# A change to a kernel

A Trainium2 kernel in raw Bass. Each change is traced through the code before it is run; then its result is given, and at the end why.

## The inputs

From the reference program:

~~~python
kernel_name = 'mk_gnn_resnorm_d1_gnn_r8_827ac8'
_drawn_inputs = setup_inputs
def setup_inputs(seed: int=0):
    np.random.seed(seed)
    _w = jnp.asarray
    def _rec_inputs():
        import jax
        import jax.numpy as jnp
        _gk = jax.random.key(seed)
        x = -0.000202 + 1 * jax.random.normal(jax.random.fold_in(_gk, 1), (12500, 64), jnp.float32)
        src = jax.random.randint(jax.random.fold_in(_gk, 2), (200000,), 0, 12500, jnp.int32)
        dst = jnp.minimum((12500 * jax.random.uniform(jax.random.fold_in(_gk, 3), (200000,)) ** 2.0).astype(jnp.int32), 99999)
        _o = jnp.argsort(dst, stable=True)
        src = src[_o]
        dst = dst[_o]
        edge_attr_41 = -0.000138925 + 0.999911 * jax.random.normal(jax.random.fold_in(_gk, 12), (200000, 41), jnp.float32)
        return (x, src, dst, edge_attr_41)
    x, src, dst, edge_attr_41 = _rec_inputs()
    def _L0_gnn_setup():
        import jax, jax.numpy as jnp
        import numpy as np
        N_NODES = 12500
        N_EDGES = 150000
        NODE_F = 64
        EDGE_F = 41
        EPS = 1e-05
        def _bn(x, gamma, beta):
            m = x.mean(axis=0)
            v = x.var(axis=0)
            return gamma * (x - m) * jax.lax.rsqrt(v + EPS) + beta
        key = jax.random.key(seed)
        ks = jax.random.split(key, 12)
        cat = 2 * NODE_F + EDGE_F
        return {'node_feats': jax.random.normal(ks[0], (N_NODES, NODE_F), dtype=jnp.float32), 'edge_feats': jax.random.normal(ks[1], (N_EDGES, EDGE_F), dtype=jnp.float32), 'src': jax.random.randint(ks[2], (N_EDGES,), 0, N_NODES, dtype=jnp.int32), 'dst': jax.random.randint(ks[3], (N_EDGES,), 0, N_NODES, dtype=jnp.int32), 'W1': jax.random.normal(ks[4], (NODE_F, cat), dtype=jnp.float32) / np.sqrt(cat), 'b1': jnp.zeros((NODE_F,), dtype=jnp.float32), 'W2': jax.random.normal(ks[5], (NODE_F, cat), dtype=jnp.float32) / np.sqrt(cat), 'b2': jnp.zeros((NODE_F,), dtype=jnp.float32), 'g1': jnp.ones((NODE_F,), dtype=jnp.float32), 'bt1': jnp.zeros((NODE_F,), dtype=jnp.float32), 'g2': jnp.ones((NODE_F,), dtype=jnp.float32), 'bt2': jnp.zeros((NODE_F,), dtype=jnp.float32), 'g3': jnp.ones((NODE_F,), dtype=jnp.float32), 'bt3': jnp.zeros((NODE_F,), dtype=jnp.float32)}
    _L0_gnn_all = _L0_gnn_setup()
    _L0_gnn_in = {k: v for k, v in _L0_gnn_all.items() if k in ('W1', 'b1', 'W2', 'b2', 'g1', 'bt1', 'g2', 'bt2', 'g3', 'bt3')}
    del _L0_gnn_all
    return {'x': x, 'src': src, 'dst': dst, 'edge_attr_41': edge_attr_41, 'L0_gnn_W1': _L0_gnn_in['W1'], 'L0_gnn_b1': _L0_gnn_in['b1'], 'L0_gnn_W2': _L0_gnn_in['W2'], 'L0_gnn_b2': _L0_gnn_in['b2'], 'L0_gnn_g1': _L0_gnn_in['g1'], 'L0_gnn_bt1': _L0_gnn_in['bt1'], 'L0_gnn_g2': _L0_gnn_in['g2'], 'L0_gnn_bt2': _L0_gnn_in['bt2'], 'L0_gnn_g3': _L0_gnn_in['g3'], 'L0_gnn_bt3': _L0_gnn_in['bt3']}
def setup_inputs(seed=0):
    import zlib
    import numpy as np
    out = dict(_drawn_inputs(seed))
    spreads = {'L0_gnn_b1': (0.0, 2.0),
     'L0_gnn_b2': (0.0, 0.1),
     'L0_gnn_g1': (1.0, 0.6),
     'L0_gnn_bt1': (0.0, 0.8),
     'L0_gnn_g2': (1.0, 0.6),
     'L0_gnn_bt2': (0.0, 2.0),
     'L0_gnn_g3': (1.0, 0.2),
     'L0_gnn_bt3': (0.0, 0.1)}
    factors = {}
    for name, (base, spread) in spreads.items():
        noise = np.random.default_rng([zlib.crc32(name.encode()), seed]).standard_normal(out[name].shape)
        drawn = base * np.exp(spread * noise) if base else spread * noise
        out[name] = jnp.asarray(drawn.astype(out[name].dtype))
    for name, factor in factors.items():
        out[name] = (out[name] * factor).astype(out[name].dtype)
    return out
~~~

## The kernel

This version passes the check below. Parts that the changes do not touch are left out, as marked.

~~~python
import numpy as np
import concourse.bass as bass
from concourse import mybir
from contextlib import ExitStack
F32 = mybir.dt.float32
I32 = mybir.dt.int32
ALU = mybir.AluOpType
ACT = mybir.ActivationFunctionType
AX = mybir.AxisListType
N_NODES, N_EDGES, F, EDGE_F = 12500, 200000, 64, 41
EPS = 1e-5
P = 128
HALF = 512
TILES = HALF // P
GROUPS = N_EDGES // (2 * HALF)
CHUNK = 3
CHUNKS = GROUPS // CHUNK
T_HALF = (N_EDGES - GROUPS * 2 * HALF) // 2
T_P = 80
T_TILES = T_HALF // T_P
HALVES = 2 * GROUPS + 2
MAIN = GROUPS * 2 * HALF
NODE_TILES = -(-N_NODES // P)
N_PAD = NODE_TILES * P
WIN = 84
WINDOWS = -(-N_NODES // WIN)
PAIRS = 7
# ... lines 28 to 37 stand in the diff
class Halves:
    def __init__(self, half, tile):
        self.half, self.tile, self.tiles = half, tile, half // tile
FULL, RAGGED = Halves(HALF, P), Halves(T_HALF, T_P)
def after(eng, sem, count):
    if isinstance(count, int) and count <= 0:
        return
    eng.wait_ge(sem, count)
def rounds(eng, total, slots, body):
    for s in range(slots):
        body(s, s, 0)
    turns = total // slots
# ... lines 50 to 56 left out
        self.c, self.slot, self.turn = c, slot, turn
        ragged = isinstance(c, int) and c == CHUNKS
        self.size, self.groups = (RAGGED, 1) if ragged else (FULL, CHUNK)
    def cols(self, buf):
        return buf[:] if self.size is FULL else buf[:, 0, 0:self.size.half]
def pipeline(eng, slots, lag, body):
# ... lines 63 to 69 left out
    turns = CHUNKS // slots
# ... lines 71 to 77 left out
def build(nc, xt, x_low, x_high, hand_src, x_nodes, src_t, src_r, dst_t, dst_r, dst_h, dst_hr, e_main, e_ragged,
          x, w_dst, w_src, w_edges, b1, g1, bt1, g2, bt2, g3, bt3, out):
    ctx = ExitStack()
    with ctx:
        def dram(name, shape, dt=F32):
# ... lines 83 to 85 left out
        dst_f = dram("dst_f", [1, N_EDGES])
# ... lines 87 to 92 left out
        def keep(name, shape, dt=F32):
            return ctx.enter_context(nc.sbuf_tensor(name, shape, dt))
        def sem(name):
            return ctx.enter_context(nc.semaphore(name))
# ... lines 97 to 115 left out
        bumps = sem("bumps")
        agg = keep("agg", [P, N_PAD])
        C_SLOTS = 12
        chunks = ctx.enter_context(ExitStack())
        s_all = chunks.enter_context(nc.sbuf_tensor("s_all", [P, C_SLOTS, CHUNK, HALF], F32))
# ... lines 121 to 123 left out
        stage = ExitStack()
        with stage:
            def sb(name, shape, dt=F32):
                return stage.enter_context(nc.sbuf_tensor(name, shape, dt))
            S = SLOTS
            src_idx = sb("src_idx", [P, GROUPS, 2 * TILES], I32)
# ... lines 130 to 154 stand in the diff
            q_out = blocks[BLOCKS:]
            p_all = s_all[:, 7:].rearrange("p s k w -> p (s k w)")
            p_out = [p_all[:, n * PAIRS * P:(n + 1) * PAIRS * P].rearrange("p (b w) -> p b w", b=PAIRS) for n in range(BLOCKS)]
            dst_hi = s_all[0:D_ROWS, 0:2].rearrange("p s k w -> p (s k) w")[:, 0:D_HALVES].bitcast(I32)
            dst_hf = s_all[0:D_ROWS, 2:4].rearrange("p s k w -> p (s k) w")[:, 0:D_HALVES]
# ... lines 160 to 163 left out
            dst_rrf = sb("dst_rrf", [2, 1, T_HALF])
            low = sb("low", [D_ROWS, 3, D_HALVES])
            low_r = sb("low_r", [2, 3, 1])
            low_i = sb("low_i", [D_ROWS, D_HALVES], I32)
            low_ri = sb("low_ri", [2, 1], I32)
# ... lines 169 to 179 stand in the diff
            iota_ps = q_ps[1][:].rearrange("p b w -> p (b w)")[:, 0:WIN]
            tiles_in, tiles_cast, places_made, iota_set, near_made = (
                sem(n) for n in ("tiles_in", "tiles_cast", "places_made", "iota_set", "near_made"))
            near_stored = [sem(f"near_stored{s}") for s in range(S)]
            src_in, dst_in, w_in, w_in2 = sem("src_in"), sem("dst_in"), sem("w_in"), sem("w_in2")
# ... lines 185 to 206 stand in the diff
            summary = stats[:, COUNTED - 1, 3:6]
            late_stats = stats[:].rearrange("p g k -> p (g k)")[:, COUNTED * 6 - 3:]
            summed_up = sem("summed_up")
            class Turns:
                def __init__(self, first, stop, by_hand, before):
                    self.first, self.stop, self.by_hand, self.before = first, stop, by_hand, before
                def tiles_by_dma(self, s, size=FULL):
# ... lines 214 to 239 left out
            def _(sp):
# ... lines 241 to 243 left out
                sp.dma_start(w_q[:], w_dst).then_inc(w_in, 16)
                sp.dma_start(w_rows[:], w_src).then_inc(w_in, 16)
                sp.dma_start(b1_all[:], b1.partition_broadcast(P)).then_inc(w_in, 16)
                for n in range(BLOCKS):
                    sp.dma_start(x_in[n], xt[n]).then_inc(x_loaded[n], 16)
# ... lines 249 to 255 stand in the diff
                sp.wait_ge(dst_cast, 2)
                sp.dma_start(dst_f[:, 0:MAIN].rearrange("a (p w) -> (a p) w", p=D_ROWS),
                             dst_hf.rearrange("p h w -> p (h w)")).then_inc(bases_out, 16)
                sp.dma_start(dst_f[:, MAIN:].rearrange("a (p w) -> (a p) w", p=2), dst_rrf[:, 0, :]).then_inc(bases_out, 16)
# ... lines 260 to 267 left out
                sp.dma_start(base_all[:], base_f.rearrange("a h -> (a h)").partition_broadcast(P)).then_inc(bases_in, 16)
# ... lines 269 to 272 left out
                    sp.wait_ge(by_dve, HAND_DONE)
                    sp.wait_ge(by_act, HAND_DONE)
                    sp.dma_start(early[n] if n < EARLY else s_in[n - EARLY], chunk_of(c)).then_inc(z_ahead, 16)
                def store_near(g, s):
# ... lines 277 to 282 stand in the diff
                        sp.wait_ge(places_made, 2)
                    w = N_PAD // PIECES
                    for table, x_t in ((low_table, x_low), (high_table, x_high)):
                        sp.dma_start(table[:, n * w:(n + 1) * w], x_t[:, n * w:(n + 1) * w]).then_inc(tables_in, 16)
                def load_hand(s, turn):
# ... lines 288 to 290 left out
                    sp.dma_start(hand_idx[s][:], hand_src[bass.ds(turn, 1), s]).then_inc(hand_loaded[s], 16)
                def load(g, s, size, general, hand_turn=None):
                    if isinstance(g, int) and FETCH_AT <= g < FETCH_AT + EARLY + C_SLOTS:
                        fetch_ahead(g - FETCH_AT)
                    if isinstance(g, int) and S <= g < S + PIECES // 2:
                        load_tables(2 * (g - S))
                        load_tables(2 * (g - S) + 1)
# ... lines 298 to 311 stand in the diff
                            sp.dma_start(q_in[s][:, h, :], q_table[bass.ds(base, WIN), :]).then_inc(q_loaded[s], 16)
                    else:
                        with sp.Fori(0, WINDOWS) as w:
# ... lines 315 to 320 stand in the diff
                        for s in range(S):
                            load(i * S + s, s, FULL, general, i)
# ... lines 323 to 328 stand in the diff
                        sp.wait_ge(near_stored[s], 16 * (-(-(GROUPS - s) // S)))
                    sp.wait_ge(z_ahead, 16 * (EARLY + C_SLOTS))
                sp.wait_ge(q_stored, 16 * BLOCKS)
                sp.wait_ge(flag_set, 1)
                spread = sp.value_load(flag[:], min_val=0, max_val=1)
# ... lines 334 to 339 left out
            def _(gp):
                def gather(g, s, size, table, tiles):
                    gp.wait_ge(idx_ready, g + 1)
                    after(gp, z_ready, g - S + 1)
                    gp.sem_inc(bumps, 1)
                    for t in range(tiles):
                        for h in range(2):
                            j = h * size.tiles + t
                            gp.indirect_dma_start(out=rows[s][0:size.tile, t, h, :], out_offset=None, in_=table,
                                                  in_offset=bass.IndirectOffsetOnAxis(ap=idx[s][0:size.tile, j:j + 1], axis=0)
# ... lines 350 to 356 stand in the diff
                for n, (t, off) in enumerate(((ident, 0), (fold, 0), (fold, -F), (fold, F))):
                    gp.wait_ge(masks, 2 + n)
                    gp.affine_select(out=t[:], in_=t[:], compare_op=ALU.not_equal, fill=1.0, base=off,
                                     pattern=[[-1, P]], channel_multiplier=1).then_inc(masks, 1)
                for g in range(S):
                    gather(g, g, FULL, x, TILES)
                gp.wait_ge(p_stored, 16 * BLOCKS)
# ... lines 364 to 371 left out
            def _(pe):
                pe.wait_ge(w_in, 48)
                for n in range(BLOCKS):
                    pe.wait_ge(x_loaded[n], 16)
                    for i, part in enumerate(PARTS_OF_BLOCK):
                        after(pe, q_biased, 2 * n + i - 1)
                        for b in range(part.start, part.stop):
                            mm = pe.matmul(q_ps[i][:, b - part.start, :], x_in[n][:, b, :], w_q[:], start=True, stop=True)
                        mm.then_inc(projected, 1)
                        after(pe, p_copied, 2 * n + i - 1)
                        for b in range(part.start, part.stop):
# ... lines 383 to 414 stand in the diff
                    eye = ident[0:size.tile, 0:size.tile]
                    if isinstance(g, int) and g < S:
                        after(pe, xg_ready, g - 1)
                        for t in range(size.tiles):
                            mm = pe.transpose(xg_ps[s % 2][:, t * size.tile:(t + 1) * size.tile], edges(t), eye)
                        mm.then_inc(turned, 1)
                        pe.wait_ge(xg_ready, g + 1)
                        mm = pe.matmul(z_ps[s % 2][:, 0:w], w_rows[:], xg[s % 2][:, 0:w], start=False, stop=True)
                    else:
                        by_dma = turns.tiles_by_dma(s, size)
                        for t in range(by_dma):
                            mm = pe.matmul(z_ps[s % 2][:, t * size.tile:(t + 1) * size.tile], edges(t), eye, start=False, stop=(t == size.tiles - 1))
                        if by_dma < size.tiles:
                            pe.wait_ge(by_dve, turns.part(s, turn) + S)
                            pe.wait_ge(by_act, turns.part(s, turn) + S)
                            mm = pe.matmul(z_ps[s % 2][:, by_dma * P:], w_rows[:], xh[:], start=False, stop=True)
                    mm.then_inc(z_ready, 1)
# ... lines 432 to 441 left out
                with pe.Else():
                    pe.sem_inc(win_used, 1)
                    all_groups(True)
            @blk.scalar
            def _(act):
                q_view, p_view = (table.rearrange("(p n b) f -> n p (b f)", p=P, b=2 * PAIRS) for table in (q_table, p_table))
                for n in range(BLOCKS):
                    for i, part in enumerate(PARTS_OF_BLOCK):
                        act.wait_ge(p_projected, 2 * n + i + 1)
                        act.activation(p_out[n][:, part, :], p_ps[i][:, 0:part.stop - part.start, :], ACT.Copy).then_inc(p_copied, 1)
                    act.wait_ge(p_copied, 2 * n + 2)
                    act.dma_start(p_view[n], p_out[n].rearrange("p b f -> p (b f)")).then_inc(p_stored, 16)
                    act.wait_ge(q_biased, 2 * n + 2)
                    act.dma_start(q_view[n], q_out[n].rearrange("p b f -> p (b f)")).then_inc(q_stored, 16)
                def copy_rows(g, s, size):
                    act.wait_ge(turned, g + 1)
                    after(act, z_ready, g - 1)
                    act.activation(xg[s % 2][:, 0:size.half], xg_ps[s % 2][:, 0:size.half], ACT.Copy).then_inc(xg_ready, 1)
                def copy_z(g, s, turn, size):
# ... lines 461 to 463 left out
                    act.activation(z_sb[s][:, 0:size.half], z_ps[s % 2][:, 0:size.half], ACT.Copy).then_inc(z_copied, 1)
                    act.wait_ge(z_copied, g + 1)
                    to = edge_mem[bass.ds(g, 1)].rearrange("a p w -> (a p) w") if size is FULL else edge_mem_r
                    act.dma_start(to, z_sb[s][:, 0:size.half]).then_inc(z_stored[s], 16)
                def gather_by_hand(s, turn):
# ... lines 469 to 478 stand in the diff
                def rows_and_z(g, s, turn, turns, size):
                    if isinstance(g, int) and g < S:
                        copy_rows(g, s, size)
                    if turns.by_hand:
                        gather_by_hand(s, turn)
                    copy_z(g, s, turn, size)
                act.sem_inc(by_act, S)
# ... lines 486 to 490 left out
                for s in range(S):
                    act.wait_ge(z_stored[s], 16 * (GROUPS // S + (s <= R_SLOT)))
# ... lines 493 to 496 left out
            def _(v):
                def indices(g, s):
                    v.tensor_copy(idx[s][:], src_idx[:, bass.ds(g, 1), :].rearrange("p a j -> p (a j)")).then_inc(idx_ready, 1)
# ... lines 500 to 510 left out
                for lo in (low, low_r):
                    v.tensor_scalar(lo[:, 0, :], lo[:, 0, :], float(N_PAD - WIN), None, ALU.min).then_inc(prep, 1)
# ... lines 513 to 517 left out
                v.sem_inc(lows, 1)
                for n in range(BLOCKS):
                    for i, part in enumerate(PARTS_OF_BLOCK):
                        pairs = part.stop - part.start
                        v.wait_ge(projected, 2 * n + i + 1)
                        v.tensor_tensor(q_out[n][:, part, :].rearrange("p b (h f) -> p (b h) f", f=F),
# ... lines 524 to 530 stand in the diff
                v.tensor_scalar(beyond[:], farthest[:], float(WIN), None, ALU.is_ge).then_inc(prep, 1)
                v.wait_ge(prep, 13)
                v.tensor_copy(flag[:], beyond[:]).then_inc(flag_set, 1)
                v.tensor_copy(iota_ps, iota_row[:]).then_inc(iota_set, 1)
# ... lines 535 to 546 left out
                def near_of(g, s, turn):
                    shape = [P, TILES, WIN]
                    after(v, near_stored[s], 16 * turn)
                    v.tensor_tensor(near_one[s][:], iota_ps.rearrange("p (a n) -> p a n", a=1).broadcast_to(shape),
                                    rel[:, bass.ds(g, 1), 0:TILES].rearrange("p a (t n) -> p (a t) n", n=1).broadcast_to(shape),
                                    ALU.is_equal).then_inc(near_made, 1)
# ... lines 553 to 580 stand in the diff
                        v.sem_inc(hot_ready, 1)
                    if hand_turn is not None:
                        gather_by_hand(s, hand_turn)
                    if more:
                        v.wait_ge(z_ready, g + 1)
                        indices(g + S, s)
                    v.wait_ge(z_copied, g + 1)
# ... lines 588 to 594 stand in the diff
                    v.wait_ge(z_counted, COUNTED)
                    v.bn_aggr(tmp[:, 10:12], stats[:, 0:COUNTED, :]).then_inc(summed_up, 1)
                    v.wait_ge(summed_up, 1)
                    v.tensor_scalar(summary[:, 0:1], tmp[:, 10:11], 0.0, float(COUNTED * HALF), ALU.mult, ALU.add).then_inc(summed_up, 1)
# ... lines 599 to 614 stand in the diff
                with v.Else():
                    all_groups(True)
                v.nop()
        stage = ExitStack()
        with stage:
            def sb(name, shape, dt=F32):
                return stage.enter_context(nc.sbuf_tensor(name, shape, dt))
# ... lines 622 to 625 left out
            z_loaded = [sem(f"z_loaded{s}") for s in range(S)]
            r_loaded, gated, s_counted = sem("r_loaded"), sem("gated"), sem("s_counted")
            aggr, paired, rooted, bn2_steps = sem("aggr2"), sem("paired2"), sem("rooted2"), sem("bn2_steps")
# ... lines 629 to 631 left out
            ones_set, high_steps, high_set, highs = (sem(n) for n in ("ones_set", "high_steps", "high_set", "highs"))
# ... lines 633 to 643 left out
            def _(sp):
# ... lines 645 to 652 left out
            def _(act):
# ... lines 654 to 665 left out
            def _(gp):
                gp.memset(ones_col[:], 1.0).then_inc(ones_set, 1)
                gp.wait_ge(s_counted, EARLY)
                gp.memset(agg[:], 0.0)
            @blk.vector
            def _(v):
                for n in range(EARLY):
                    v.wait_ge(gated, n + 1)
                    for k in range(CHUNK):
                        ins = v.bn_stats(stats[:, (C_SLOTS + n) * CHUNK + k, :], early[n][:, k, :])
                    ins.then_inc(s_counted, 1)
                def count(n, c, s, turn):
                    v.wait_ge(gated, EARLY + n + 1)
                    for k in range(CHUNK):
                        ins = v.bn_stats(stats[:, bass.ds(c * CHUNK + k, 1), :].rearrange("p a k -> p (a k)"), s_in[s][:, k, :])
                    ins.then_inc(s_counted, 1)
# ... lines 682 to 686 left out
                v.tensor_tensor(high[:, 0:1], bn2[:, 0:1], bn2[:, 1:2], ALU.add).then_inc(high_steps, 1)
# ... lines 688 to 692 left out
                v.tensor_tensor(high_count[:], pair_ps[0:1, 2:3], beyond[:], ALU.add).then_inc(high_steps, 1)
# ... lines 694 to 700 left out
            def _(pe):
# ... lines 702 to 705 left out
        stage = ExitStack()
        with stage:
            def sb(name, shape, dt=F32):
                return stage.enter_context(nc.sbuf_tensor(name, shape, dt))
            H, BATCH = 6, 6
# ... lines 711 to 716 left out
            near_loaded = [sem(f"near_loaded{s}") for s in range(2)]
# ... lines 718 to 720 left out
            sum_ps = [stage.enter_context(nc.psum_tensor(f"sum_ps{s}", [P, 512], F32)) for s in range(CHUNK)]
            iota_ps = stage.enter_context(nc.psum_tensor("iota_ps", [P, 512], F32))
            iota_set = sem("iota_set3")
            z_loaded = [sem(f"z_loaded3{s}") for s in range(S)]
            gated = sem("gated3")
            cleared, raised, capped, logged, lined, maxed, h_ready = (
                sem(n) for n in ("cleared", "raised", "capped", "logged", "lined", "maxed", "h_ready"))
            h_turned, rows_ready, near_ready, summed, rel_made, win_near, win_summed, win_added = (
                sem(n) for n in ("h_turned", "rows_ready", "near_ready", "summed", "rel_made", "win_near", "win_summed", "win_added"))
# ... lines 730 to 742 left out
            def _(sp):
# ... lines 744 to 755 left out
            def _(act):
# ... lines 757 to 781 left out
            def _(gp):
# ... lines 783 to 789 left out
            def _(pe):
                def window_sums(m, k, hots):
                    n = m.size
                    for t in range(n.tiles):
                        for h in range(2):
                            mm = pe.matmul(sum_ps[k][h * F:(h + 1) * F, 0:WIN], h_rows[m.slot % 2][0:n.tile, k, t, h * F:(h + 1) * F],
                                           hots[0:n.tile, h * n.tiles + t, :], start=(t == 0), stop=(t == n.tiles - 1))
                    return mm
                def step(back, general):
                    if m := back(2):
                        pe.wait_ge(h_ready, m.c + 1)
                        for k in range(m.groups):
                            after(pe, rows_ready, m.c * CHUNK + k - 3)
                            for t in range(m.size.tiles):
                                mm = pe.transpose(turn_of(m, k)[0:m.size.tile, t, :], h_buf[m.slot % H][:, k, t * m.size.tile:(t + 1) * m.size.tile], ident[:])
# ... lines 805 to 825 left out
            def _(v):
                def equal(hots, places):
                    shape = list(hots.shape)
# ... lines 829 to 837 left out
                def add(m, k, h, base):
# ... lines 839 to 857 left out
                def bases_of(m):
                    row = base_c[:, m.c, 0:2 * m.groups]
                    _, bases = nc.values_load_multi_w_load_instructions(
                        row, engines=[mybir.EngineType.DVE], min_val=0, max_val=N_PAD - WIN,
                        skip_runtime_bounds_check_because="the bases are clipped to this range where they are made")
                    return bases
                def all_plain():
# ... lines 865 to 867 left out
                    for t in range(CHUNKS + 4):
                        rows, sums, hots = item(t - 2), item(t - 3), item(t - 1)
# ... lines 870 to 916 left out
        stage = ExitStack()
        with stage:
            def sb(name, shape, dt=F32):
                return stage.enter_context(nc.sbuf_tensor(name, shape, dt))
# ... lines 921 to 938 left out
            y_ps = [stage.enter_context(nc.psum_tensor(f"y_ps{s}", [P, 512], F32)) for s in range(S)]
# ... lines 940 to 952 left out
            def _(sp):
# ... lines 954 to 959 left out
            def _(gp):
# ... lines 961 to 983 left out
            def _(pe):
                for n in range(N):
                    after(pe, f_counted, n - S + 1)
                    after(pe, f_copied, n - S + 1)
                    for h in range(2):
                        mm = pe.matmul(y_ps[n % S][h * F:(h + 1) * F, 0:width(n)], fold[:, 0:F],
                                       agg[:, h * N_HALF + PARTS[n].start:h * N_HALF + PARTS[n].stop], start=True, stop=True)
                    mm.then_inc(folded, 1)
# ... lines 992 to 1010 left out
            def _(act):
# ... lines 1012 to 1035 left out
            def _(v):
# ... lines 1037 to 1046 left out
                for n in range(N):
                    part = refine[n % V][:, 0:width(n)]
                    v.wait_ge(inv_squared, n + 1)
                    v.scalar_tensor_tensor(part, var_ps[n % V][:, 0:width(n)], eps[:], part, ALU.add, ALU.mult).then_inc(multiplied, 1)
                    v.scalar_tensor_tensor(y[:, PARTS[n]], y_ps[n % S][:, 0:width(n)], shift[:], inv_dev[n % S][:, 0:width(n)],
                                           ALU.add, ALU.mult).then_inc(divided, 1)
                    v.wait_ge(multiplied, n + 1)
                    v.tensor_scalar(part, part, -0.5, 1.5, ALU.mult, ALU.add).then_inc(refined, 1)
# ... lines 1055 to 1059 left out
def norm_coefficients(v, stats, counted, count, gamma, beta, coef, tmp, pair, aggr, paired, rooted, steps):
    n = [0]
    def step(ins):
        n[0] += 1
        ins.then_inc(steps, 1)
# ... lines 1065 to 1067 left out
    v.sem_inc(aggr, 1)
# ... lines 1069 to 1073 left out
    v.sem_inc(aggr, 1)
    v.wait_ge(paired, 2)
    step(v.tensor_scalar(tmp[:, 6:7], pair[:, 1:2], 0.5, EPS, ALU.mult, ALU.add))
    v.sem_inc(aggr, 1)
# ... lines 1078 to 1082 left out
def kernel(**inputs):
# ... lines 1084 to 1086 left out
    x, src, dst, e = a["x"], a["src"], a["dst"], a["edge_attr_41"]
    w1 = a["L0_gnn_W1"]
    x_pad = np.zeros((N_PAD, F), x.dtype)
    x_pad[:N_NODES] = x
    xt = x_pad.reshape(P, BLOCKS, PAIRS, 2, F).transpose(1, 3, 4, 2, 0).reshape(BLOCKS, P, PAIRS, P)
    def by_half(v, width):
        return v.reshape(2, -1, width).transpose(0, 2, 1).reshape(2 * width, -1)
    def by_tile(v):
# ... lines 1095 to 1114 stand in the diff
        "xt": xt, "x_low": x_low, "x_high": x_high, "hand_src": hand_src, "x_nodes": by_half(x, F),
# ... lines 1116 to 1123 stand in the diff
    arrays = {k: np.ascontiguousarray(v) for k, v in arrays.items()}
    nc = bacc.Bacc("TRN2", target_bir_lowering=False, num_devices=1)
    args = [nc.dram_tensor(k, v.shape, mybir.dt.from_np(v.dtype), kind="ExternalInput").ap() for k, v in arrays.items()]
    out = nc.dram_tensor("out", (P, N_NODES // 2), F32, kind="ExternalOutput").ap()
# ... lines 1128 to 1130 left out
~~~

## The check

Each version is built for the chip and then run in the instruction-level simulator with its race detector on. The run must end, and the outputs must be finite and agree with the reference within bounds. A version can fail by a data race, a semaphore race, a deadlock, NaN or inf, wrong values, a read of memory that it has not written, or a refusal by the build. The simulator fills memory that was never written with NaN and refuses most reads of bytes that still belong to an earlier tile.

## Change 1, to the kernel above

~~~diff
--- before.py
+++ after.py
@@ -28,10 +28,10 @@
 BLOCKS = NODE_TILES // (2 * PAIRS)
 PARTS_OF_BLOCK = [slice(0, 4), slice(4, PAIRS)]
 SLOTS = 4
-BY_HAND = P // (2 * SLOTS)
+BY_DVE, BY_ACT = 22, 10
 HAND = range(3, 43)
 PIECES = 16
-E_ROWS = 48
+E_ROWS = P - WIN
 D_ROWS, D_HALVES = 78, 5
 EXP_CAP = 1e18
 PLAIN_MAX = 40.0
@@ -130,25 +130,26 @@
             src_idx_r = sb("src_idx_r", [T_P, 2 * T_TILES], I32)
             idx = [sb(f"idx{s}", [P, 2 * TILES], I32) for s in range(S)]
             rows = [sb(f"rows{s}", [P, TILES, 2, F]) for s in range(S)]
-            xg = [sb(f"xg{s}", [P, HALF]) for s in range(2)]
+            spare = s_all[:, 7:].rearrange("p s k w -> p (s k w)")[:, BLOCKS * PAIRS * P:]
+            xg = [spare[:, s * HALF:(s + 1) * HALF] for s in range(2)]
             low_table = s_all[:].rearrange("p s k w -> p (s k w)")[:, 0:N_PAD]
             high_table = agg
-            hand_idx = [sb(f"hand_idx{s}", [1, 4 * BY_HAND], I32) for s in range(S)]
+            hand_idx = [sb(f"hand_idx{s}", [1, 2 * P // S], I32) for s in range(S)]
             xh = sb("xh", [P, P])
-            e_in = [sb(f"e_in{s}", [2 * E_ROWS, HALF]) for s in range(S)]
-            q_in = [sb(f"q_in{s}", [WIN, 2, F]) for s in range(S)]
-            d_two = [sb(f"d_two{n}", [F + 1, 2, HALF]) for n in range(S // 2)]
-            d_in = [d_two[s // 2][s % 2 * F:s % 2 * F + 1] for s in range(S)]
+            into_z = [sb(f"into_z{s}", [P, 2, HALF]) for s in range(S)]
+            with_w = [sb(f"with_w{s}", [P, 2, F]) for s in range(S)]
+            hot = [into_z[s][0:WIN] for s in range(S)]
+            e_in = [into_z[s][WIN:] for s in range(S)]
+            q_in = [with_w[s][0:WIN] for s in range(S)]
+            d_in = [sb(f"d_in{s}", [WIN, 2, HALF]) for s in range(2)]
             near_one = [sb(f"near_one{s}", [P, TILES, WIN]) for s in range(S)]
             base_all = sb("base_all", [P, HALVES])
             z_sb = [sb(f"z_sb{s}", [P, HALF]) for s in range(S)]
-            hot = sb("hot", [WIN, 2, HALF])
-            qw_in = sb("qw_in", [WIN, F])
-            w_edge = sb("w_edge", [2 * E_ROWS, P])
+            with_w_all = sb("with_w_all", [P, F])
+            qw_in = with_w_all[0:WIN]
             w_rows = sb("w_rows", [P, P])
             w_q = sb("w_q", [P, P])
             b1_all = sb("b1_all", [P, F])
-            ones = sb("ones", [P, P])
             stats = sb("stats", [P, GROUPS + 1, 6])
             blocks = [agg[:, n * PAIRS * P:(n + 1) * PAIRS * P].rearrange("p (b w) -> p b w", b=PAIRS) for n in range(2 * BLOCKS)]
             x_in = blocks[:BLOCKS]
@@ -169,11 +170,11 @@
             reach_row = sb("reach_row", [1, HALVES])
             farthest = sb("farthest", [1, 1])
             iota_p = sb("iota_p", [P, 1])
-            node_col = sb("node_col", [P, HALVES])
             win_col = sb("win_col", [P, WINDOWS])
             z_ps = [stage.enter_context(nc.psum_tensor(f"z_ps{s}", [P, HALF], F32)) for s in range(2)]
             xg_ps = [stage.enter_context(nc.psum_tensor(f"xg_ps{s}", [P, HALF], F32)) for s in range(2)]
-            d_ps = stage.enter_context(nc.psum_tensor("d_ps", [P, 2, HALF], F32))
+            node_ps = stage.enter_context(nc.psum_tensor("node_ps", [P, HALF], F32))
+            node_col = node_ps[:, 0:HALVES]
             q_ps = [stage.enter_context(nc.psum_tensor(f"q_ps{s}", [P, 4, 2 * F], F32)) for s in range(2)]
             p_ps = [z_ps[s][:].rearrange("p (b w) -> p b w", b=4) for s in range(2)]
             pair = q_ps[0][:, 0, :]
@@ -185,22 +186,23 @@
             x_loaded = [sem(f"x_loaded{n}") for n in range(BLOCKS)]
             q_stored = sem("q_stored")
             projected, q_biased = sem("projected"), sem("q_biased")
-            p_projected, p_copied, p_stored = sem("p_projected"), sem("p_copied"), sem("p_stored")
-            hot_used = sem("hot_used")
             tables_in, by_dve, by_act = sem("tables_in"), sem("by_dve"), sem("by_act")
             hand_loaded = [sem(f"hand_loaded{s}") for s in range(S)]
+            p_projected, p_copied, p_stored = sem("p_projected"), sem("p_copied"), sem("p_stored")
             dst_cast, lows, bases_out, bases_in, flag_set = (sem(n) for n in ("dst_cast", "lows", "bases_out", "bases_in", "flag_set"))
             made, masks, prep = sem("made"), sem("masks"), sem("prep")
             loaded = [sem(f"loaded{s}") for s in range(S)]
+            d_loaded = [sem(f"d_loaded{s}") for s in range(2)]
             q_loaded = [sem(f"q_loaded{s}") for s in range(S)]
             gathered = [sem(f"gathered{s}") for s in range(S)]
             z_stored = [sem(f"z_stored{s}") for s in range(S)]
-            idx_ready, turned, xg_ready, dst_spread, hot_ready = (
-                sem(n) for n in ("idx_ready", "turned", "xg_ready", "dst_spread", "hot_ready"))
+            idx_ready, turned, xg_ready, hot_ready = (
+                sem(n) for n in ("idx_ready", "turned", "xg_ready", "hot_ready"))
             z_ready, z_copied, z_counted = sem("z_ready"), sem("z_copied"), sem("z_counted")
             z_ahead = sem("z_ahead")
             win_loaded, win_hot, win_used = sem("win_loaded"), sem("win_hot"), sem("win_used")
             aggr, paired, rooted, bn1_steps = sem("aggr"), sem("paired"), sem("rooted"), sem("bn1_steps")
+            D_LAG = 2
             R_SLOT, R_TURN = GROUPS % S, GROUPS // S
             FETCH_AT = HAND.stop * S
             COUNTED = GROUPS // S * S - S
@@ -249,7 +251,10 @@
                 sp.dma_start(dst_ti, dst_t).then_inc(tiles_in, 16)
                 sp.dma_start(dst_tri, dst_r).then_inc(tiles_in, 16)
                 sp.dma_start(src_idx_r[:], src_r).then_inc(w_in2, 16)
-                sp.dma_start(w_edge[:], w_edges).then_inc(w_in2, 16)
+                for s in range(S):
+                    for h in range(2):
+                        sp.dma_start(with_w[s][WIN:, h, :], w_edges).then_inc(w_in2, 16)
+                sp.dma_start(with_w_all[WIN:], w_edges).then_inc(w_in2, 16)
                 for n, v in enumerate((g1, bt1, g2, bt2, g3, bt3)):
                     for h in range(2):
                         sp.dma_start(gb[h * F:(h + 1) * F, n:n + 1], v.rearrange("(f a) -> f a", a=1)).then_inc(w_in2, 16)
@@ -277,6 +282,11 @@
                     sp.wait_ge(near_made, g + 1)
                     sp.dma_start(near_mem[bass.ds(g, 1)].rearrange("a p w -> (a p) w"),
                                  near_one[s][:].rearrange("p t n -> p (t n)")).then_inc(near_stored[s], 16)
+                def spread_dst(g, s, size):
+                    after(sp, hot_ready, g - 1)
+                    sp.dma_start(d_in[s % 2][:, :, 0:size.half],
+                                 dst_f[:, bass.ds(g * 2 * HALF, 2 * size.half)].rearrange("a (h w) -> (a h) w", h=2).partition_broadcast(WIN)
+                                 ).then_inc(d_loaded[s % 2], 16)
                 def load_tables(n):
                     if n == 0:
                         sp.wait_ge(p_stored, 16 * BLOCKS)
@@ -298,14 +308,14 @@
                     after(sp, z_ready, g - S + 1)
                     if not isinstance(g, int) or g >= S:
                         store_near(g - S, s)
+                    if not isinstance(g, int) or g >= S:
+                        spread_dst(g - D_LAG, (s - D_LAG) % S, FULL)
                     if hand_turn is not None:
                         load_hand(s, hand_turn)
                     if size is FULL:
-                        sp.dma_start(e_in[s][:], e_main[bass.ds(g, 1)].rearrange("a r w -> (a r) w")).then_inc(loaded[s], 16)
+                        sp.dma_start(e_in[s], e_main[bass.ds(g, 1)].rearrange("a r h w -> (a r) h w")).then_inc(loaded[s], 16)
                     else:
-                        sp.dma_start(e_in[s][:, 0:size.half], e_ragged).then_inc(loaded[s], 16)
-                    sp.dma_start(d_in[s][:, :, 0:size.half],
-                                 dst_f[:, bass.ds(g * 2 * HALF, 2 * size.half)].rearrange("a (h w) -> a h w", h=2)).then_inc(loaded[s], 16)
+                        sp.dma_start(e_in[s][:, :, 0:size.half], e_ragged).then_inc(loaded[s], 16)
                     if not general:
                         for h in range(2):
                             base = sp.value_load(base_s[:, bass.ds(g * 2 + h, 1)], min_val=0, max_val=N_PAD - WIN)
@@ -315,6 +325,8 @@
                             sp.wait_ge(win_used, g * WINDOWS + w + 1)
                             sp.dma_start(qw_in[:], q_table[bass.ds(w * WIN, WIN), :]).then_inc(win_loaded, 16)
                 def all_groups(general):
+                    for g in range(S - D_LAG):
+                        spread_dst(g, g, FULL)
                     for g in range(HAND.start * S):
                         load(g, g % S, FULL, general)
                     with sp.Fori(HAND.start, HAND.stop) as i:
@@ -323,6 +335,9 @@
                     for g in range(FETCH_AT, GROUPS):
                         load(g, g % S, FULL, general)
                     load(GROUPS, R_SLOT, RAGGED, general)
+                    for g in range(GROUPS + 1 - D_LAG, GROUPS):
+                        spread_dst(g, g % S, FULL)
+                    spread_dst(GROUPS, R_SLOT, RAGGED)
                     for g in range(GROUPS + 1 - S, GROUPS):
                         store_near(g, g % S)
                     for s in range(S):
@@ -350,7 +365,6 @@
                                                   ).then_inc(gathered[s], 16)
                 for t in (ident, fold):
                     gp.memset(t[:], 0.0).then_inc(masks, 1)
-                gp.memset(ones[:], 1.0).then_inc(made, 1)
                 gp.iota(iota_row[:], [[1, WIN]], base=0, channel_multiplier=0, allow_small_or_imprecise_dtypes=True).then_inc(made, 1)
                 gp.iota(iota_p[:], [[0, 1]], base=0, channel_multiplier=1, allow_small_or_imprecise_dtypes=True).then_inc(made, 1)
                 gp.iota(win_col[:], [[WIN, WINDOWS]], base=0, channel_multiplier=1, allow_small_or_imprecise_dtypes=True).then_inc(made, 1)
@@ -383,32 +397,29 @@
                             mm = pe.matmul(p_ps[i][:, b - part.start, :], x_in[n][:, b, :], w_rows[:], start=True, stop=True)
                         mm.then_inc(p_projected, 1)
                 pe.wait_ge(p_copied, 2 * BLOCKS)
-                pe.wait_ge(w_in2, 14 * 16)
-                pe.wait_ge(made, 4)
+                pe.wait_ge(w_in2, (14 + 2 * S) * 16)
+                pe.wait_ge(made, 3)
                 pe.wait_ge(masks, 6)
-                def window(s, w, which):
+                def window(s, w, which, height, first):
                     for h in range(2):
-                        mm = pe.matmul(z_ps[s % 2][h * F:(h + 1) * F, 0:w], which(h), hot[:, h, 0:w], start=False, stop=False)
+                        mm = pe.matmul(z_ps[s % 2][h * F:(h + 1) * F, 0:w], which(h)[0:height], into_z[s][0:height, h, 0:w], start=first, stop=False)
                     return mm
                 def group(g, s, turn, turns, size, general):
                     w = size.half
-                    pe.wait_ge(loaded[s], 32 * turn + 32)
-                    after(pe, hot_ready, g)
-                    for h in range(2):
-                        mm = pe.matmul(d_ps[0:WIN, h, 0:w], ones[s % 2 * F:s % 2 * F + 1, 0:WIN], d_in[s][:, h, 0:w], start=True, stop=True)
-                    mm.then_inc(dst_spread, 1)
                     after(pe, z_copied, g - 1)
-                    pe.matmul(z_ps[s % 2][:, 0:w], w_edge[:], e_in[s][:, 0:w], start=True, stop=False)
+                    pe.wait_ge(loaded[s], 16 * turn + 16)
                     if not general:
                         pe.wait_ge(q_loaded[s], 32 * turn + 32)
                         pe.wait_ge(hot_ready, g + 1)
-                        window(s, w, lambda h: q_in[s][:, h, :]).then_inc(hot_used, 1)
+                        window(s, w, lambda h: with_w[s][:, h, :], P, True)
                     else:
-                        pe.sem_inc(bumps, 1)
-                        with pe.Fori(0, WINDOWS) as k:
+                        pe.wait_ge(win_loaded, (g * WINDOWS + 1) * 16)
+                        pe.wait_ge(win_hot, g * WINDOWS + 1)
+                        window(s, w, lambda h: with_w_all, P, True).then_inc(win_used, 1)
+                        with pe.Fori(1, WINDOWS) as k:
                             pe.wait_ge(win_loaded, (g * WINDOWS + k + 1) * 16)
                             pe.wait_ge(win_hot, g * WINDOWS + k + 1)
-                            window(s, w, lambda h: qw_in[:]).then_inc(win_used, 1)
+                            window(s, w, lambda h: with_w_all, WIN, False).then_inc(win_used, 1)
                     pe.wait_ge(gathered[s], turns.gathered(s, turn, size))
                     def edges(t):
                         return rows[s][0:size.tile, t, :, :].rearrange("p h f -> p (h f)")
@@ -469,10 +480,10 @@
                     act.wait_ge(hand_loaded[s], 16 * (turn - HAND.start + 1))
                     act.sem_inc(bumps, 1)
                     _, places = nc.values_load_multi_w_load_instructions(
-                        hand_idx[s][:, 2 * BY_HAND:], engines=[mybir.EngineType.Activation], min_val=0, max_val=N_NODES - 1,
+                        hand_idx[s][:, 2 * BY_DVE:], engines=[mybir.EngineType.Activation], min_val=0, max_val=N_NODES - 1,
                         skip_runtime_bounds_check_because="src holds rows of x")
-                    for j in range(BY_HAND):
-                        col = (2 * s + 1) * BY_HAND + j
+                    for j in range(BY_ACT):
+                        col = s * P // S + BY_DVE + j
                         ins = act.activation(xh[:, col:col + 1], low_table[:, bass.ds(places[2 * j], 1)], ACT.Identity,
                                              bias=high_table[:, bass.ds(places[2 * j + 1], 1)])
                     ins.then_inc(by_act, 1)
@@ -524,7 +535,7 @@
                                         q_ps[i][:, 0:pairs, :].rearrange("p b (h f) -> p (b h) f", f=F),
                                         b1_all[:].rearrange("p (a f) -> p a f", a=1).broadcast_to([P, 2 * pairs, F]), ALU.add).then_inc(q_biased, 1)
                 v.wait_ge(bases_in, 48)
-                v.wait_ge(made, 4)
+                v.wait_ge(made, 3)
                 v.tensor_reduce(farthest[:], reach_row[:], AX.X, ALU.max).then_inc(prep, 1)
                 v.tensor_scalar(node_col[:], base_all[:], iota_p[:], None, ALU.add).then_inc(prep, 1)
                 v.wait_ge(prep, 12)
@@ -553,28 +564,28 @@
                 def gather_by_hand(s, turn):
                     v.wait_ge(hand_loaded[s], 16 * (turn - HAND.start + 1))
                     v.sem_inc(bumps, 1)
-                    _, places = nc.values_load_multi_w_load_instructions(
-                        hand_idx[s][:, 0:2 * BY_HAND], engines=[mybir.EngineType.DVE], min_val=0, max_val=N_NODES - 1,
-                        skip_runtime_bounds_check_because="src holds rows of x")
-                    for j in range(BY_HAND):
-                        col = 2 * s * BY_HAND + j
-                        ins = v.tensor_tensor(xh[:, col:col + 1], low_table[:, bass.ds(places[2 * j], 1)],
-                                              high_table[:, bass.ds(places[2 * j + 1], 1)], ALU.add)
+                    for first in range(0, BY_DVE, BY_DVE // 2):
+                        _, places = nc.values_load_multi_w_load_instructions(
+                            hand_idx[s][:, 2 * first:2 * first + BY_DVE], engines=[mybir.EngineType.DVE], min_val=0, max_val=N_NODES - 1,
+                            skip_runtime_bounds_check_because="src holds rows of x")
+                        for j in range(BY_DVE // 2):
+                            col = s * P // S + first + j
+                            ins = v.tensor_tensor(xh[:, col:col + 1], low_table[:, bass.ds(places[2 * j], 1)],
+                                                  high_table[:, bass.ds(places[2 * j + 1], 1)], ALU.add)
                     ins.then_inc(by_dve, 1)
-                def group(g, s, size, general, more, hand_turn=None):
-                    v.wait_ge(dst_spread, g + 1)
+                def group(g, s, turn, size, general, more, hand_turn=None):
+                    v.wait_ge(d_loaded[s % 2], 16 * (2 * turn + s // 2 + 1))
                     if not general:
-                        after(v, hot_used, g)
-                        for h in range(2):
-                            hots = v.tensor_scalar(hot[:, h, 0:size.half], d_ps[0:WIN, h, 0:size.half],
-                                                   node_col[0:WIN, bass.ds(g * 2 + h, 1)], None, ALU.is_equal)
-                        hots.then_inc(hot_ready, 1)
+                        shape = [WIN, 2, size.half]
+                        v.tensor_tensor(hot[s][:, :, 0:size.half], d_in[s % 2][:, :, 0:size.half],
+                                        node_col[0:WIN, bass.ds(g * 2, 2)].rearrange("p (h a) -> p h a", a=1).broadcast_to(shape),
+                                        ALU.is_equal).then_inc(hot_ready, 1)
                     else:
                         v.sem_inc(bumps, 1)
                         with v.Fori(0, WINDOWS) as k:
                             v.wait_ge(win_used, g * WINDOWS + k + 1)
                             for h in range(2):
-                                hots = v.tensor_scalar(hot[:, h, 0:size.half], d_ps[0:WIN, h, 0:size.half],
+                                hots = v.tensor_scalar(hot[s][:, h, 0:size.half], d_in[s % 2][:, h, 0:size.half],
                                                        win_col[0:WIN, bass.ds(k, 1)], None, ALU.is_equal)
                             hots.then_inc(win_hot, 1)
                         v.wait_ge(win_hot, g * WINDOWS + WINDOWS)
@@ -588,7 +599,7 @@
                     v.bn_stats(stats[:, bass.ds(g, 1), :].rearrange("p a k -> p (a k)"), z_sb[s][:, 0:size.half]).then_inc(z_counted, 1)
                 def all_groups(general):
                     def full(g, s, turn, turns):
-                        group(g, s, FULL, general, True, turn if turns.by_hand else None)
+                        group(g, s, turn, FULL, general, True, turn if turns.by_hand else None)
                         near_of(g, s, turn)
                     v.sem_inc(by_dve, S)
                     all_turns(v, full, GROUPS // S - 1)
@@ -599,16 +610,16 @@
                     v.tensor_copy(summary[:, 1:2], tmp[:, 10:11]).then_inc(summed_up, 1)
                     v.tensor_scalar(summary[:, 2:3], tmp[:, 11:12], float(COUNTED * HALF), None, ALU.mult).then_inc(summed_up, 1)
                     for g in range(COUNTED, GROUPS):
-                        group(g, g % S, FULL, general, g + S < GROUPS)
+                        group(g, g % S, g // S, FULL, general, g + S < GROUPS)
                         near_of(g, g % S, g // S)
                         if g + S == GROUPS:
                             v.tensor_copy(idx[g % S][0:T_P, 0:2 * T_TILES], src_idx_r[:]).then_inc(idx_ready, 1)
-                    group(GROUPS, R_SLOT, RAGGED, general, False)
+                    group(GROUPS, R_SLOT, R_TURN, RAGGED, general, False)
                     v.wait_ge(summed_up, 4)
                     norm_coefficients(v, late_stats, z_counted, GROUPS + 1, gb[:, 0:1], gb[:, 1:2], bn1,
                                       tmp, pair, aggr, paired, rooted, bn1_steps)
                 v.wait_ge(flag_set, 1)
-                v.wait_ge(w_in2, 14 * 16)
+                v.wait_ge(w_in2, (14 + 2 * S) * 16)
                 spread = v.value_load(flag[:], min_val=0, max_val=1)
                 with v.If(spread < 1):
                     all_groups(False)
@@ -1095,20 +1106,20 @@
         return v[:MAIN].reshape(GROUPS, 2, TILES, P).transpose(3, 0, 1, 2), v[MAIN:].reshape(2, T_TILES, T_P).transpose(2, 0, 1)
     src_t, src_r = by_tile(src)
     by_hand = src[:MAIN].reshape(GROUPS, 2, TILES, P)[SLOTS - 1:GROUPS // SLOTS * SLOTS:SLOTS, :, TILES - 1]
-    hand_src = by_hand.transpose(0, 2, 1).reshape(-1, SLOTS, 4 * BY_HAND)
+    hand_src = by_hand.transpose(0, 2, 1).reshape(-1, SLOTS, 2 * P // SLOTS)
     x_low, x_high = np.zeros((P, N_PAD), x.dtype), np.zeros((P, N_PAD), x.dtype)
     x_low[:F, :N_NODES] = x.T
     x_high[F:, :N_NODES] = x.T
     dst_t, dst_r = by_tile(dst)
-    e_main = np.zeros((GROUPS, 2, E_ROWS, HALF), e.dtype)
-    e_main[:, :, :EDGE_F] = e[:MAIN].reshape(GROUPS, 2, HALF, EDGE_F).transpose(0, 1, 3, 2)
-    e_ragged = np.zeros((2, E_ROWS, T_HALF), e.dtype)
-    e_ragged[:, :EDGE_F] = e[MAIN:].reshape(2, T_HALF, EDGE_F).transpose(0, 2, 1)
+    e_main = np.zeros((GROUPS, E_ROWS, 2, HALF), e.dtype)
+    e_main[:, :EDGE_F] = e[:MAIN].reshape(GROUPS, 2, HALF, EDGE_F).transpose(0, 3, 1, 2)
+    e_ragged = np.zeros((E_ROWS, 2, T_HALF), e.dtype)
+    e_ragged[:EDGE_F] = e[MAIN:].reshape(2, T_HALF, EDGE_F).transpose(2, 0, 1)
     w_src = np.zeros((2, F, 2, F), w1.dtype)
     w_dst = np.zeros((2, F, 2, F), w1.dtype)
-    w_edges = np.zeros((2, E_ROWS, 2, F), w1.dtype)
+    w_edges = np.zeros((E_ROWS, F), w1.dtype)
+    w_edges[:EDGE_F] = w1[:, 2 * F:].T
     for h in range(2):
-        w_edges[h, :EDGE_F, h] = w1[:, 2 * F:].T
         w_src[h, :, h] = w1[:, :F].T
         w_dst[h, :, h] = w1[:, F:2 * F].T
     arrays = {
@@ -1116,8 +1127,8 @@
         "src_t": src_t.reshape(P, GROUPS, 2 * TILES), "src_r": src_r.reshape(T_P, 2 * T_TILES),
         "dst_t": dst_t.reshape(P, GROUPS, 2 * TILES), "dst_r": dst_r.reshape(T_P, 2 * T_TILES), "dst_h": dst[:MAIN].reshape(D_ROWS, D_HALVES, HALF),
         "dst_hr": dst[MAIN:].reshape(2, 1, T_HALF),
-        "e_main": e_main.reshape(GROUPS, 2 * E_ROWS, HALF), "e_ragged": e_ragged.reshape(2 * E_ROWS, T_HALF),
-        "x": x, "w_dst": w_dst.reshape(P, P), "w_src": w_src.reshape(P, P), "w_edges": w_edges.reshape(2 * E_ROWS, P), "b1": a["L0_gnn_b1"],
+        "e_main": e_main, "e_ragged": e_ragged,
+        "x": x, "w_dst": w_dst.reshape(P, P), "w_src": w_src.reshape(P, P), "w_edges": w_edges, "b1": a["L0_gnn_b1"],
         "g1": a["L0_gnn_g1"], "bt1": a["L0_gnn_bt1"], "g2": a["L0_gnn_g2"], "bt2": a["L0_gnn_bt2"],
         "g3": a["L0_gnn_g3"], "bt3": a["L0_gnn_bt3"],
     }
~~~

### Trace

1. Hunks in order.
 - Constants: 16 columns of `xh` per engine per slot become `BY_DVE, BY_ACT = 22, 10`; `E_ROWS` goes from 48 to 44.
 - Buffers: `xg` moves into the tail of `s_all`. `e_in` and `hot` become rows of `into_z[s]`, `q_in` and the edge weights rows of `with_w[s]`, `qw_in` a part of `with_w_all`. `d_in` has two slots of [84,2,512]. `ones`, `w_edge`, `d_two` go.
 - PSUM: two-bank `d_ps` goes, `node_ps` comes, holding `node_col`.
 - Semaphores: `hot_used`, `dst_spread` go; `d_loaded[2]` comes.
 - SP: nine weight DMAs, `spread_dst`, and one `loaded` DMA per load.
 - GpSimd: the `ones` memset goes.
 - PE: the dst spread and edge matmuls go; `window` opens the accumulation at full height.
 - ACT and DVE: the hand split; DVE builds `hot` from `d_in` and `node_col`.
 - Host: arrays are re-laid.

2. Sizes. `GROUPS` = 195, `MAIN` = 199680, `T_HALF` = 160, `HALVES` = 392, `R_SLOT` = 3, `R_TURN` = 48, `N_PAD` = 12544, `BLOCKS` = 7. Per partition the removed buffers total 29472 bytes (`xg` 4096, `e_in` 8192, `q_in` 2048, `d_two` 8192, `hot` 4096, `qw_in` 256, `w_edge` 512, `ones` 512, `node_col` 1568). The added ones total 26880 (16384 + 2048 + 8192 + 256). SBUF shrinks. PSUM is `z_ps` 2, `xg_ps` 2, `node_ps` 1, `q_ps` 2: seven banks of eight.

3. Does `xg` in `s_all` collide? `s_all[:, 7:]` has 7680 columns per partition and `p_out` fills 7·7·128 = 6272, leaving 1408 for 1024. In whole-buffer columns `xg` is 17024..18048, while `low_table` ends at 12544. Slot 11 of `s_in` does cover `xg`, and `fetch_ahead` writes it only from `g` = 172 on. SP has by then passed `after(sp, z_ready, g - S + 1)`, at least 169, whereas `xg` is last read by group 3. That wait orders it. Lines 160 to 163 are left out and could place something over `xg`; beyond slot 11 of `s_in`, nothing printed does.

4. Counts. `w_in2`: 1 (`src_idx_r`) + 8 (`with_w`) + 1 (`with_w_all`) + 12 (`gb`) = 22, matching `14 + 2 * S`. `made`: three iotas remain, and both printed waits ask 3. `loaded[s]`: one DMA per load, and the wait is `16 * turn + 16`. All agree.

5. Is `d_loaded` counted right? The DVE waits `16 * (2 * turn + s // 2 + 1)`. With g = 4·turn + s, g // 2 = 2·turn + s // 2, so g = 0 asks 16 on slot 0, g = 2 asks 32, g = 3 asks 32 on slot 1, and g = 195 (turn 48, s 3) asks 16·98. Slot 1 receives the odd groups 1..195, which is 98 DMAs. The DMA page of the Trainium skill warns that two DMAs in flight on one semaphore can fill each other's count. Here `after(sp, hot_ready, g - 1)` means that group g−2 was consumed, so its DMA had landed.

6. Is every group spread once? The start issues 0 and 1. `load(4)` issues 2 at slot (0−2)%4 = 2, `load(5)` issues 3, and a Fori trip at i = 10, s = 0 (g = 40) issues 38 at slot 2. `load(195)` issues 193 at slot 1. The tail issues 194 (slot 2) and 195 as RAGGED (slot 3). Complete, with matching parity.

7. Can the narrow path deadlock? `load(g)` waits `z_ready` ≥ g−3, which needs group g−4; destinations up to g−3 are already issued. `store_near(g-4)` needs `near_of(g-4)`, which follows that group on the DVE. Then `spread_dst(g-2)` needs `hot_ready` ≥ g−3, done by group g−4. For g = 6: group 2 must finish, and its spread was in `load(4)`. No cycle.

8. And the general path? SP in `load(2)` loops `sp.wait_ge(win_used, g * WINDOWS + w + 1)`; w = 1 needs PE to have used window 0 of group 2, which needs the DVE to pass `d_loaded` for group 2, whose DMA is issued only in `load(4)`. That is a real deadlock. Does the check reach it? `beyond` is set when the farthest reach is ≥ 84. Destinations follow 12500·u², sorted; 512 edges at u near 1 span about 2·12500·512/200000 = 64 nodes with a spread of about 2.8. Reaching 84 is some seven sigma away, and ragged halves are shorter. So `v.If(spread < 1)` takes `all_groups(False)`, and this cycle stays unexecuted.

9. Reuse of `into_z[s]`. E rows: SP's `z_ready` ≥ g−3 orders the DMA after group g−4's matmuls. Hot rows: the DVE passed `z_copied` of group g−1 before group g, and ACT copies only after `z_ready`. The q rows of `with_w[s]` share SP's wait; their edge rows are written once and covered by `w_in2`. The tensor_tensor writes partitions 0..83 and the DMA 84..127, so they are disjoint.

10. Is the PE read fully written? K = 128 rows: 84 hot plus 44 edge rows, columns 0:w in both; ragged writes 0:160 and reads 0:160. `q_loaded`, `loaded` and `hot_ready` all precede the matmul. Edge rows 41..43 are host zeros on both operands.

11. Accumulation. Each half's matmul has `start=True` into partitions 0..63 or 64..127 of one bank. The PSUM page of the Trainium skill says that `first_mm` clears the bank only on the quadrants written, so the second start leaves the first half's bits alone. Each covers all w columns, and the later `start=False` matmuls add to them. `after(pe, z_copied, g - 1)` precedes the opening write.

12. New DVE operand: `node_col` in PSUM, `d_in` in SBUF, output SBUF fp32. The same skill page allows one PSUM tensor input, and this has one. `node_col` is written under `prep` and waited at 12 and 13 before use; only the DVE touches that bank in printed lines. The view [84,2] broadcast to [84,2,512] pairs half h with column 2g+h, matching `dst_f` order g, h, w.

13. Does `spread_dst` read written DRAM? `dst_f` goes out under `bases_out`; its wait must be in lines 260 to 267, left out. In printed order the spread follows the `flag_set` wait; the earliest reads move from the load body to the start of `all_groups`. Shape: [1,1024] to [2,512], broadcast to [84,2,512], matching `d_in`.

14. Hand columns. The DVE reads index 0:22 and 22:44, eleven pairs each, into columns 32s + 0..21; ACT reads 44:64, ten pairs, into 32s + 22..31. All 32 are covered, `hand_src` keeps 64 per slot, and each engine still increments once. The second register load follows the first batch in program order, with 22 values live instead of 32.

15. Values: z[h,f] = Σ q·onehot + Σ w1[f,128+r]·e[r], with `w_edges[:EDGE_F] = w1[:, 2 * F:].T` and `e_main` as (g, r, h, w). It equals the old block-diagonal product.

16. Weighing. The one real fault, the general-path cycle, lies in a branch these inputs should not take. The riskiest new access is the two-slot `d_in` refill, closed by `after(sp, hot_ready, g - 1)`. What remains is the unseen slot use of `s_all` and unseen users of removed names. A pass is forecast.

Verdict before the run: it passes the check (chance of passing: 86 in 100).

### Result

The version deadlocked.

~~~text
DeadlockException: Deadlock detected!
simulate(): machine quiescent with 29 timeline(s) still parked — deadlock:
  Core 0: SP waits for DVE, DVE waits for SP.
  The program has branches, so an instruction said to be still to come may never run.
  Core 0: SP is stuck at I-844 (EventSemaphore, just before kernel.py:280): by_dve (Sem125) is 162 and must be >= 164. DVE I-6322 (TensorTensor, kernel.py:573) adds 1 on each pass of its loop, and DVE is stuck in that loop at I-28801; 8 more instructions would add to it.
  Core 0: DVE is stuck at I-28801 (FusedRegOps, just before kernel.py:580): d_loaded0 (Sem146) is 1360 and must be >= 1376. SP I-850 (DMACopy, kernel.py:287) would add 16, but comes 4 instructions after I-844, where SP is stuck; 32 more instructions would add to it.
  Core 0: ACT is stuck at I-5486 (RegisterAlu, just before ke
~~~

## Trying a fix

SP waits for `by_dve` 164 in `fetch_ahead`; it stands at 162. `d_loaded0` is 1360, 85 spreads covering groups 0 to 168; DVE needs the 86th, group 170's. The ACT line is cut. The count 164 is `S` plus 160 hand groups, 12 to 171. `load(172)` calls `fetch_ahead(0)` before `spread_dst(170)`; group 171's spread waits for `load(173)`. DVE gathers only after its `d_loaded` wait, so neither moves. The lagged `spread_dst` in `load` set this off. Both spreads must precede the first fetch: starting at group 174 and fetching three chunks there keeps the lag and the last fetch's place. Moving the spread up in `load` would miss 171. The general path's cycle (step 8) is the same slip; there each spread goes before its own windows.

~~~diff
--- before.py
+++ after.py
@@ -301,6 +301,7 @@
                     sp.dma_start(hand_idx[s][:], hand_src[bass.ds(turn, 1), s]).then_inc(hand_loaded[s], 16)
                 def load(g, s, size, general, hand_turn=None):
-                    if isinstance(g, int) and FETCH_AT <= g < FETCH_AT + EARLY + C_SLOTS:
-                        fetch_ahead(g - FETCH_AT)
+                    if isinstance(g, int) and FETCH_AT + D_LAG <= g < FETCH_AT + EARLY + C_SLOTS:
+                        for n in range(0 if g == FETCH_AT + D_LAG else g - FETCH_AT, g - FETCH_AT + 1):
+                            fetch_ahead(n)
                     if isinstance(g, int) and S <= g < S + PIECES // 2:
                         load_tables(2 * (g - S))
@@ -309,5 +310,7 @@
                     if not isinstance(g, int) or g >= S:
                         store_near(g - S, s)
-                    if not isinstance(g, int) or g >= S:
+                    if general:
+                        spread_dst(g, s, size)
+                    elif not isinstance(g, int) or g >= S:
                         spread_dst(g - D_LAG, (s - D_LAG) % S, FULL)
                     if hand_turn is not None:
@@ -326,6 +329,7 @@
                             sp.dma_start(qw_in[:], q_table[bass.ds(w * WIN, WIN), :]).then_inc(win_loaded, 16)
                 def all_groups(general):
-                    for g in range(S - D_LAG):
-                        spread_dst(g, g, FULL)
+                    if not general:
+                        for g in range(S - D_LAG):
+                            spread_dst(g, g, FULL)
                     for g in range(HAND.start * S):
                         load(g, g % S, FULL, general)
@@ -336,7 +340,8 @@
                         load(g, g % S, FULL, general)
                     load(GROUPS, R_SLOT, RAGGED, general)
-                    for g in range(GROUPS + 1 - D_LAG, GROUPS):
-                        spread_dst(g, g % S, FULL)
-                    spread_dst(GROUPS, R_SLOT, RAGGED)
+                    if not general:
+                        for g in range(GROUPS + 1 - D_LAG, GROUPS):
+                            spread_dst(g, g % S, FULL)
+                        spread_dst(GROUPS, R_SLOT, RAGGED)
                     for g in range(GROUPS + 1 - S, GROUPS):
                         store_near(g, g % S)
~~~

By `load(174)`, groups 170 and 171 have their spreads, and loads 172 and 173 wait only for groups up to 169, so DVE can reach 164. `fetch_ahead(0)` to `fetch_ahead(2)` are called together and the later ones at their old groups, so `z_ahead` keeps its total. Every group is still spread once on either path, with no buffer added. What remains is a race or wrong values after group 170, hidden by the early stop, and the left-out start of `fetch_ahead`. Chance of passing: 84 in 100.

The patched version passed the check.

The run confirms that the narrow path now ends with correct values; the patched version was not run on a chip. The first hunk cures the fault; it calls `fetch_ahead(0)` two loads later and `fetch_ahead(1)` one load later than before. Spreading 170 and 171 between the Fori and the loop from `FETCH_AT` should also do on the narrow path, if `load(172)` and `load(173)` then leave theirs out, so that neither group is spread twice; that was not run. The three general-path hunks give up the two-group lag there; these inputs should not reach that branch, so the pass does not show that they are right.

## Why change 1 failed

The deciding rule is the code's: SP issues in program order, and its wait needs a DMA that stands later in its own stream. In the passing kernel `load(g)` itself fetched `d_in` for g, so both groups' destinations were issued before the first fetch. On a chip (not run) these semaphore waits could not be met either; the Trainium skill's page on hangs lists unsatisfiable waits as a cause.

The trace in hindsight. Step 7 went wrong. It asked "can the narrow path deadlock?" but took only the `z_ready`, `store_near` and `hot_ready` waits, ran g = 6, and closed with "No cycle". It left out `fetch_ahead`, whose `sp.wait_ge(by_dve, HAND_DONE)` is printed and which `load` calls before everything else. Step 3 had even named g = 172 as the first fetch, but treated it only as buffer reuse. Running that iteration in printed order would have shown the miss. Step 16 carried it into the forecast when it called the general-path cycle "the one real fault".

Step 3 also misplaced its ordering: `fetch_ahead` precedes `after(sp, z_ready, g - S + 1)` in `load(172)`, so the `z_ready` bound passed by then is 168 from `load(171)`. Slot 11 is the last one fetched, in `load(183 + EARLY)`, when 169 has been passed, so its conclusion about `xg` still stands.

Step 8's general-path cycle is sound on the printed lines. The patched version removes it on those lines, since group 2 is now spread in `load(2)` above the window loop.

To carry over. When a load is moved later in an issuing engine's stream, go through every wait that now stands above it, helpers and special iterations included, and check that the consumer can reach the count asked for without that load.
